# A change to a kernel

A Trainium2 kernel in raw Bass. Each change is traced through the code before it is run; then its result is given, and at the end why.

## The inputs

From the reference program:

~~~python
kernel_name = 'mk_dlrm_tower_d1_rec_r8_15f584'
~~~

The reference program's inputs, by name, type and shape:

~~~text
dense_ctx: float32 [512, 16]
ids: int32 [512, 32]
tbl_0: float32 [1000, 256]
tbl_1: float32 [12500, 256]
tbl_2: float32 [1250, 256]
tbl_3: float32 [1250, 256]
tbl_4: float32 [1250, 256]
tbl_5: float32 [1000, 256]
tbl_6: float32 [12500, 256]
tbl_7: float32 [12500, 256]
tbl_8: float32 [1000, 256]
tbl_9: float32 [1000, 256]
tbl_10: float32 [1250, 256]
tbl_11: float32 [1250, 256]
tbl_12: float32 [12500, 256]
tbl_13: float32 [1000, 256]
tbl_14: float32 [1250, 256]
tbl_15: float32 [12500, 256]
tbl_16: float32 [12500, 256]
tbl_17: float32 [1000, 256]
tbl_18: float32 [1250, 256]
tbl_19: float32 [1000, 256]
tbl_20: float32 [12500, 256]
tbl_21: float32 [12500, 256]
tbl_22: float32 [1000, 256]
tbl_23: float32 [1250, 256]
tbl_24: float32 [1250, 256]
tbl_25: float32 [1000, 256]
tbl_26: float32 [1250, 256]
tbl_27: float32 [1000, 256]
tbl_28: float32 [1000, 256]
tbl_29: float32 [1000, 256]
tbl_30: float32 [1000, 256]
tbl_31: float32 [1250, 256]
W_top1: float32 [512, 512]
b_top1: float32 [512]
W_top2: float32 [512, 256]
b_top2: float32 [256]
W_top3: float32 [256, 1]
~~~

## The kernel

This version passes the check below. Lines that stand in the diff are not repeated here, as marked.

~~~python
from contextlib import ExitStack
import numpy as np
import concourse.bass as bass
from concourse import mybir
F32 = mybir.dt.float32
F32R = mybir.dt.float32r
I32 = mybir.dt.int32
ALU = mybir.AluOpType
ACT = mybir.ActivationFunctionType
P = 128
Q = 32
QUADS = P // Q
N_FIELDS = 32
LOOKED_UP = 4, 8
PER_GATHER = 4
SAMPLES = P // PER_GATHER
GROUP = QUADS
GROUPS = SAMPLES // GROUP
HALF_BATCHES = 8
HALF = HALF_BATCHES * SAMPLES
GATHERS = [(N_FIELDS - n) // PER_GATHER for n in LOOKED_UP]
FILLS = [(n + 1) // 2 for n in GATHERS]
BLOCK = 128
# ... lines 24 to 51 stand in the diff
    B = out.shape[1]
    NB = B // BLOCK
    NM = NB * BATCHES
# ... lines 55 to 68 stand in the diff
        def sem(name):
            return ctx.enter_context(nc.semaphore(name))
        ids_sb = sb("ids_sb", [P, CHUNKS + 2 * NG], I32)
        chunk_rows_sb = ids_sb[:, 0:CHUNKS].bitcast(F32)
# ... lines 73 to 85 stand in the diff
        w1_sb = sb("w1_sb", [P, JJ, H1])
        w2_sb = sb("w2_sb", [P, N1, H2])
        w3_sb = sb("w3_sb", [P, N2])
        b1_sb = sb("b1_sb", [P, N1])
        b2_sb = sb("b2_sb", [P, N2])
# ... lines 91 to 109 stand in the diff
        biases_in = sem("biases_in")
        ident_zeroed = sem("ident_zeroed")
        ident_set = sem("ident_set")
        ids_ready = sem("ids_ready")
        high_ready = sem("high_ready")
        low_ready = sem("low_ready")
        one_hot_ready = sem("one_hot_ready")
        chunk_used = sem("chunk_used")
        found_kept = sem("found_kept")
        gathered = [sem(f"gathered{n}") for n in range(ROWS)]
        transposed = sem("transposed")
        xt_act = sem("xt_act")
        xt_dve = sem("xt_dve")
        kept_act = sem("kept_act")
        kept_dve = sem("kept_dve")
        dots_done = sem("dots_done")
        moved_act = sem("moved_act")
        moved_dve = sem("moved_dve")
        l1_done = sem("l1_done")
        h1_ready = sem("h1_ready")
        l2_done = sem("l2_done")
        h2_ready = sem("h2_ready")
        l3_done = sem("l3_done")
        y_ready = sem("y_ready")
        stored = sem("stored")
        def half_of(n):
            return n // HALF_BATCHES
        def first_fill(n):
            return sum(FILLS[half_of(m)] for m in range(n))
        def batch_fill(f):
            n = next(m for m in range(NM) if f < first_fill(m + 1))
            return n, f - first_fill(n)
        def fill_gathers(f):
            n, u = batch_fill(f)
# ... lines 144 to 150 stand in the diff
        def fill_parts(f):
# ... lines 152 to 173 stand in the diff
            b, at = v // UNIT, s * Q + v % UNIT * UNIT * GROUPS
            first, number = batches[0], len(batches)
            bank, u = dots_place(v * UNIT + first)
            for q in range(QUADS):
                skip = int(q == 0)
# ... lines 179 to 184 stand in the diff
            sp.dma_start(ids_sb[:], ids).then_inc(ids_in, 16)
# ... lines 186 to 222 stand in the diff
                load_dense(b)
            sp.wait_ge(y_ready, NB)
            sp.dma_start(out, y[:]).then_inc(stored, 16)
            sp.wait_ge(stored, 16)
        @block.gpsimd
        def _(pool):
            nc.gpsimd.memset(ident[:], 0.0).then_inc(ident_zeroed, 1)
            pool.wait_ge(ident_zeroed, 1)
            nc.gpsimd.affine_select(out=ident[:], in_=ident[:], compare_op=ALU.not_equal, fill=1.0, base=0,
                                    pattern=[[-1, P]], channel_multiplier=1).then_inc(ident_set, 1)
            pool.wait_ge(ids_ready, 1)
            for f in range(NF):
                if fill_gathers(f)[-1] >= ROWS:
                    pool.wait_ge(transposed, next(e for e in range(f) if fill_gathers(f)[-1] - ROWS in fill_gathers(e)) + 1)
                for i in fill_gathers(f):
                    nc.gpsimd.indirect_dma_start(
                        rows[:, i % ROWS, :], None, table, bass.IndirectOffsetOnAxis(ap=row_ids[:, i:i + 1], axis=0)
                    ).then_inc(gathered[i % ROWS], 16)
        @block.vector
        def _(dve):
            nc.vector.memset(pairs[0:Q, :, 0, :], 0.0).then_inc(no_pairs_zeroed, 1)
            dve.wait_ge(ids_in, 16)
# ... lines 245 to 269 stand in the diff
            def move(v, quads, batches=range(UNIT)):
                dve.wait_ge(dots_done, v * UNIT + batches[-1] + 1)
                if v % UNIT == 0 and v // UNIT >= 2:
                    dve.wait_ge(l1_done, N1 * (v // UNIT - 1))
                for s in quads:
                    for to, source in moves(v, s, batches):
                        done = nc.vector.tensor_copy(to, source)
# ... lines 277 to 320 stand in the diff
                    act.wait_ge(transposed, f + 1)
# ... lines 322 to 328 stand in the diff
            def move(v, quads, batches=range(UNIT)):
                act.wait_ge(dots_done, v * UNIT + batches[-1] + 1)
                if v % UNIT == 0 and v // UNIT >= 2:
                    act.wait_ge(l1_done, N1 * (v // UNIT - 1))
                for s in quads:
                    for to, source in moves(v, s, batches):
                        done = nc.scalar.copy(to, source)
                done.then_inc(moved_act, 1)
            def relu1(b, of, chunks):
                act.wait_ge(l1_done, b * N1 + chunks[-1] + 1)
                if b:
                    act.wait_ge(l2_done, b * N2)
                for k in chunks:
                    nc.scalar.activation(h1[:, k, :], of[k], ACT.Relu, bias=b1_sb[:, k:k + 1]).then_inc(h1_ready, 1)
            def relu2(b, of, chunks):
                act.wait_ge(l2_done, b * N2 + chunks[-1] + 1)
                for k in chunks:
                    nc.scalar.activation(h2[:, k, :], of[k], ACT.Relu, bias=b2_sb[:, k:k + 1]).then_inc(h2_ready, 1)
            def keep_y(b, of):
                act.wait_ge(l3_done, b + 1)
                nc.scalar.copy(y[:, b * BLOCK:(b + 1) * BLOCK], of).then_inc(y_ready, 1)
# ... lines 350 to 382 stand in the diff
                relu1(NB - 1, last_l1_ps, [k])
            relu2(NB - 1, last_l2_ps, range(N2 - 1))
            keep_y(NB - 1, last_l3_ps)
        @block.tensor
# ... lines 387 to 410 stand in the diff
                for t, i in enumerate(fill_gathers(f)):
# ... lines 412 to 421 stand in the diff
                    pe.wait_ge(xt_act, on_act)
                    if on_dve:
                        pe.wait_ge(xt_dve, on_dve)
                    if n % 2:
                        pe.wait_ge(kept_dve, n // 2 + 1)
                    else:
                        pe.wait_ge(kept_act, n // 2 + 1)
                    if n % UNIT == 0 and v >= 2 or n == NM - 1:
                        unit = v - 2 if n < NM - 1 else v - 1
                        pe.wait_ge(moved_act, unit + 1)
                        pe.wait_ge(moved_dve, unit + 1)
                bank, u = dots_place(n)
                for g in groups:
                    for c in range(DC):
                        for s in range(GROUP):
                            x = xt[:, n % KEEP, c, g * GROUP + s, :]
                            done = nc.tensor.matmul(dots_ps[bank][Q * s:Q * (s + 1), u, g, :], x, x,
                                                    start=(c == 0), stop=(c == DC - 1))
                if groups[-1] == GROUPS - 1:
                    done.then_inc(dots_done, 1)
            def layer1(b, n, columns, to):
                for j in columns:
                    done = nc.tensor.matmul(to, w1_sb[:, j, n * P:(n + 1) * P], pairs[:, b % 2, j, :],
                                            start=(j == 0), stop=(j == JJ - 1))
                if columns[-1] == JJ - 1:
                    done.then_inc(l1_done, 1)
            def pairs_complete(b):
                moved = UNIT * (b + 1) + (b == NB - 1)
                pe.wait_ge(moved_dve, moved)
                pe.wait_ge(moved_act, moved)
                pe.wait_ge(dense_in, 16 * (b + 1))
            def layer1_half(b, i):
                if i == 0:
# ... lines 455 to 462 stand in the diff
            def layer2(n, k, to):
                done = nc.tensor.matmul(to[n], w2_sb[:, k, n * P:(n + 1) * P], h1[:, k, :],
                                        start=(k == 0), stop=(k == N1 - 1))
                if k == N1 - 1:
                    done.then_inc(l2_done, 1)
            def layer3(b, to):
                pe.wait_ge(h2_ready, N2 * (b + 1))
                for k in range(N2):
# ... lines 471 to 510 stand in the diff
                        layer2(n, k - 1, last_l2_ps)
            layer3(b, last_l3_ps)
def kernel(**inputs):
    import concourse.bacc as bacc
    from concourse.bass_utils import run_bass_kernel_spmd
    a = {k: np.asarray(v) for k, v in inputs.items()}
    ids, dense = a["ids"], a["dense_ctx"]
    B, F = ids.shape
    nb, nm = B // BLOCK, B // SAMPLES
    tables = [a[f"tbl_{f}"] for f in range(F)]
    by_size = sorted(range(F), key=lambda f: -tables[f].shape[0])
    most, least = max(LOOKED_UP), min(LOOKED_UP)
    order = sorted(by_size[:F - most]) + sorted(by_size[F - most:F - least]) + sorted(by_size[F - least:])
    looked_up = order[F - least:] + order[F - most:F - least]
    samples = np.arange(B).reshape(nb, GROUP, BATCHES, GROUPS).transpose(0, 2, 3, 1).reshape(nm, SAMPLES)
    ids_m = ids[samples]
    gathered = order[:F - least]
    first_row = np.cumsum([0] + [tables[f].shape[0] for f in gathered[:-1]]).astype(np.int32)
    places = [(m, t * PER_GATHER) for m in range(nm) for t in range(GATHERS[m // HALF_BATCHES])]
    per_gather = np.stack([ids_m[m][:, gathered[t:t + PER_GATHER]].reshape(P) for m, t in places], axis=1)
    base = np.stack([np.tile(first_row[t:t + PER_GATHER], SAMPLES) for m, t in places], axis=1)
    chunks = 8
    n_rows = tables[looked_up[0]].shape[0]
    kr = P
    assert n_rows <= kr * chunks and all(tables[f].shape[0] == n_rows for f in looked_up)
    filled = [np.pad(tables[f], ((0, kr * chunks - n_rows), (0, 0))) for f in looked_up]
    chunk_rows = np.arange(kr * chunks, dtype=np.float32).reshape(kr, chunks)
    W1 = a["W_top1"]
    H1 = W1.shape[1]
    row_of = np.zeros((F, F), np.int64)
    iu, ju = np.triu_indices(F, k=1)
    row_of[iu, ju] = row_of[ju, iu] = np.arange(len(iu))
    i, j = np.nonzero(np.triu(np.ones((F, F), np.int64), k=1))
    w1 = np.zeros((QUADS, Q, JJ, H1), W1.dtype)
    w1[j // JJ, i, j % JJ] = W1[row_of[np.array(order)[i], np.array(order)[j]]]
    w1[0, 0:dense.shape[1], 0] = W1[len(iu):]
    arrays = {
        "table": np.concatenate([tables[f] for f in gathered], axis=0),
        "ids": np.concatenate([chunk_rows.view(np.int32), per_gather, base], axis=1),
        "small_tables": np.stack([t.reshape(kr, chunks, -1) for t in filled]),
        "small_ids": ids_m[:, :, looked_up].reshape(B, most).T[None],
        "dense": dense.T,
        "w1": w1.reshape(P, JJ, H1),
        "b1": a["b_top1"].reshape(-1, P).T,
        "w2": a["W_top2"].reshape(H1 // P, P, -1).transpose(1, 0, 2),
        "b2": a["b_top2"].reshape(-1, P).T,
        "w3": a["W_top3"].reshape(-1, P).T,
    }
    arrays = {k: np.ascontiguousarray(v) for k, v in arrays.items()}
    nc = bacc.Bacc("TRN2", target_bir_lowering=False, num_devices=1)
    args = [nc.dram_tensor(k, v.shape, mybir.dt.from_np(v.dtype), kind="ExternalInput").ap() for k, v in arrays.items()]
    args.append(nc.dram_tensor("out", (1, B), F32, kind="ExternalOutput").ap())
    build_tower(nc, *args)
    got = run_bass_kernel_spmd(nc, [arrays], core_ids=[0]).results[0]["out"]
    return got.reshape(B, 1)
~~~

## The check

Each version is built for the chip and then run in the instruction-level simulator with its race detector on. The run must end, and the outputs must be finite and agree with the reference within bounds. A version can fail by a data race, a semaphore race, a deadlock, NaN or inf, wrong values, a read of memory that it has not written, or a refusal by the build. The simulator fills memory that was never written with NaN and refuses most reads of bytes that still belong to an earlier tile.

## Change 1, to the kernel above

~~~diff
--- before.py
+++ after.py
@@ -24,28 +24,25 @@
 BATCHES = BLOCK // SAMPLES
 UNIT = 2
 JJ = N_FIELDS // QUADS
-KEEP = 5
+KEEP = 7
 ROWS = 28
-TABLES = 4
-VISIT_IDS = 4
+TABLES = 2
+TABLE_IDS = 4
 ONE_HOTS = 8
 AHEAD = 4
-DVE_QUADS = 3
 LAST_QUADS = range(2), range(2, QUADS)
-FILL_BEHIND = [2, 4, 6, 7, 9, 11, 13, 15]
-EARLY = len(FILL_BEHIND)
-TWOS_AT = [1, 2] * 10 + [1, 1]
-DOTS_AT = [*range(0, 24, 2), *range(24, 32), 33, 34, 36, 37, 39, 40, 42, 43, 45, 46]
-MOVES_AT = {7: 0, 15: 1, 23: 2, 28: 3, 32: 4, 38: 5, 44: 6}
-FIRST_HALF_AT = 47
-LAYER1_AT = {24: (0, [0]), 25: (0, [1, 2]), 26: (0, [3]), 27: (0, [4]), 28: (0, [5]), 29: (0, [6, 7]),
-             30: (1, [0]), 31: (1, [1]), 32: (1, [2]), 33: (1, [3]), 34: (1, [4]), 35: (1, [5, 6]), 36: (1, [7]),
-             40: (2, [0]), 41: (2, [1, 2, 3]), 42: (2, [4]), 43: (2, [5]), 44: (2, [6, 7])}
-RELU1_AT = {30: 0, 37: 1, 45: 2}
-LAYER2_AT = {32: 0, 38: 1, 46: 2}
-RELU2_AT = {33: 0, 39: 1, 47: 2}
-LAYER3_AT = {34: 0, 40: 1}
-KEEP_AT = {35: 0, 41: 1}
+FILLS_BEHIND = {2: (0, 1), 4: (2, 3), 6: (4, 5), 8: (6, 7), 10: (8, 9), 12: (10, 11), 14: (12, 13)}
+EARLY = 14
+ROUND_FILLS = 3
+LEAD_DOTS = [[0], [2], [4], [6], [8], [10], [13], [15], [17], [19], [21], [23], [25], [27, 28]]
+TRAIL_DOTS = [[1], [3], [5], [7], [9], [11, 12], [14], [16], [18], [20], [22], [24], [26], [29]]
+ROUNDS = len(LEAD_DOTS)
+TWOS_IN = [3, 3, 3, 3, 2, 2] + [0] * (ROUNDS - 6)
+LAYER1_IN = {5: (0, [0]), 6: (0, [1, 2, 3, 4]), 7: (0, [5, 6, 7]), 8: (1, [0, 1]), 9: (1, [2, 3, 4]),
+             10: (1, [5, 6, 7]), 12: (2, [0, 1, 2, 3]), 13: (2, [4, 5, 6, 7])}
+LAYER2_IN = {8: 0, 11: 1}
+LAYER3_IN = {9: 0, 12: 1}
+MOVES_IN = {2: 0, 4: 1, 6: 2, 7: 3, 9: 4, 11: 5, 13: 6}
 def build_tower(nc, table, ids, small_tables, small_ids, dense, w1, b1, w2, b2, w3, out):
     D = table.shape[1]
     DC = D // P
@@ -55,14 +52,12 @@
     H1, H2 = w1.shape[2], w2.shape[2]
     N1, N2 = H1 // P, H2 // P
     KR, CHUNKS = small_tables.shape[1:3]
-    VISITS = sum(LOOKED_UP)
-    TWOS = VISITS * CHUNKS // 2
+    TWOS = LOOKED_UP[1] * CHUNKS // 2
     FIRST_TWOS = LOOKED_UP[0] * CHUNKS // 2
     NG = sum(GATHERS) * HALF_BATCHES
     NF = sum(FILLS) * HALF_BATCHES
     assert DC == 2 and KR == P and N_FIELDS == Q and NM == 2 * HALF_BATCHES
-    assert LOOKED_UP[0] == TABLES and LOOKED_UP[1] == 2 * TABLES and FILL_BEHIND[-1] < FIRST_TWOS
-    assert sum(TWOS_AT) == TWOS - FIRST_TWOS and len(DOTS_AT) == 2 * (NM - 1)
+    assert sum(TWOS_IN) == TWOS - FIRST_TWOS and NF == EARLY + ROUNDS * ROUND_FILLS
     with ExitStack() as ctx:
         def sb(name, shape, dt=F32):
             return ctx.enter_context(nc.sbuf_tensor(name, shape, dt))
@@ -73,13 +68,13 @@
         gather_ids = ids_sb[:, CHUNKS:].rearrange("p (h i) -> p h i", h=2)
         row_ids = sb("row_ids", [P, NG], I32)
         ident = sb("ident", [P, P])
-        visit_ids_sb = sb("visit_ids_sb", [KR, VISIT_IDS, HALF], I32)
+        small_ids_sb = sb("small_ids_sb", [KR, TABLE_IDS, B], I32)
         with nc.sbuf_tensor("low", [KR, TABLES, CHUNKS, D], F32R) as low:
             pass
         small_sb = sb("small_sb", [KR, TABLES, CHUNKS, D])
         high = sb("high", [KR, TABLES, CHUNKS, D], F32R)
-        one_hot = sb("one_hot", [KR, ONE_HOTS, HALF], F32R)
-        kept = [sb(f"kept{h}", [P, DC, HALF, LOOKED_UP[h]]) for h in range(2)]
+        one_hot = sb("one_hot", [KR, ONE_HOTS, B], F32R)
+        kept = sb("kept", [P, DC, B, LOOKED_UP[1]])
         rows = sb("rows", [P, ROWS, D])
         xt = sb("xt", [P, KEEP, DC, SAMPLES, N_FIELDS])
         pairs = sb("pairs", [P, 2, JJ, BLOCK])
@@ -91,19 +86,19 @@
         h1 = sb("h1", [P, N1, BLOCK])
         h2 = sb("h2", [P, N2, BLOCK])
         y = sb("y", [1, B])
-        xt_ps = [ctx.enter_context(nc.psum_tensor(f"xt_ps{n}", [P, 512], F32)) for n in range(2)]
-        banks = [ctx.enter_context(nc.psum_tensor(f"bank{n}", [P, 512], F32)) for n in range(6)]
-        found_ps = [[bank[:, 0:HALF] for bank in banks[0:2]], [bank[:, 0:HALF] for bank in banks[2:4]]]
-        dots_ps = [bank[:].rearrange("p (u g j) -> p u g j", u=UNIT, g=GROUPS) for bank in banks[4:6]]
-        l1_ps = [[bank[:, n * BLOCK:(n + 1) * BLOCK] for n in range(N1)] for bank in banks[0:2]]
-        l2_ps = [banks[2][:, n * BLOCK:(n + 1) * BLOCK] for n in range(N2)]
-        l3_ps = banks[2][0:1, N2 * BLOCK:(N2 + 1) * BLOCK]
-        last_l1_ps = [bank[:, 0:BLOCK] for bank in (*xt_ps, banks[1], banks[3])]
-        last_l2_ps = [bank[:, 0:BLOCK] for bank in (banks[0], banks[5])]
-        last_l3_ps = banks[4][0:1, 0:BLOCK]
+        xt_ps = [ctx.enter_context(nc.psum_tensor(f"xt_ps{n}", [P, 512], F32)) for n in range(3)]
+        banks = [ctx.enter_context(nc.psum_tensor(f"bank{n}", [P, 512], F32)) for n in range(5)]
+        found_ps = banks[0:2]
+        dots_ps = [bank[:].rearrange("p (u g j) -> p u g j", u=UNIT, g=GROUPS) for bank in banks[2:4]]
+        l1_ps = [[bank[:, n * BLOCK:(n + 1) * BLOCK] for n in range(N1)] for bank in (banks[4], banks[0])]
+        l2_ps = [banks[1][:, n * BLOCK:(n + 1) * BLOCK] for n in range(N2)]
+        l3_ps = banks[1][0:1, N2 * BLOCK:(N2 + 1) * BLOCK]
+        last_l1_ps = [bank[:, 0:BLOCK] for bank in (*xt_ps, banks[0])]
+        last_l2_ps = [bank[:, 0:BLOCK] for bank in (banks[4], banks[3])]
+        last_l3_ps = banks[2][0:1, 0:BLOCK]
         ids_in = sem("ids_in")
         small_in = [[sem(f"small_in{k}_{c}") for c in range(0, CHUNKS, 2)] for k in range(TABLES)]
-        visit_ids_in = [sem(f"visit_ids_in{v}") for v in range(VISIT_IDS)]
+        small_ids_in = [sem(f"small_ids_in{k}") for k in range(TABLE_IDS)]
         no_pairs_zeroed = sem("no_pairs_zeroed")
         dense_in = sem("dense_in")
         weights_in = sem("weights_in")
@@ -144,7 +139,7 @@
             first = sum(GATHERS[half_of(m)] for m in range(n))
             return range(first + 2 * u, first + min(2 * u + 2, GATHERS[half_of(n)]))
         def by_dve(f):
-            return f >= EARLY and f % 2 == 1
+            return f >= EARLY and f % 3 == 0
         def moved_fills(f):
             on_dve = sum(by_dve(g) for g in range(f + 1))
             return f + 1 - on_dve, on_dve
@@ -152,22 +147,22 @@
             n, u = batch_fill(f)
             at, fields = 2 * PER_GATHER * u, PER_GATHER * len(fill_gathers(f))
             to = xt[:, n % KEEP, :, :, at:at + fields]
-            bank = xt_ps[f % 2][:, 0:DC * SAMPLES * fields]
+            bank = xt_ps[f % 3][:, 0:DC * SAMPLES * fields]
             return (to.rearrange("d c s (t f) -> d (c s) t f", f=PER_GATHER),
                     bank.rearrange("d (t r f) -> d r t f", r=DC * SAMPLES, f=PER_GATHER))
         def kept_parts(n):
-            h, at = half_of(n), n % HALF_BATCHES * SAMPLES
-            return xt[:, n % KEEP, :, :, N_FIELDS - LOOKED_UP[h]:], kept[h][:, :, at:at + SAMPLES, :]
-        def table_of(v):
-            return v if v < LOOKED_UP[0] else v - LOOKED_UP[0]
-        def new_two(two):
-            v = 2 * two // CHUNKS
-            if v < LOOKED_UP[0]:
-                return two
-            return two - FIRST_TWOS if table_of(v) >= LOOKED_UP[0] else None
-        def twos_at(at):
-            first = FIRST_TWOS + sum(TWOS_AT[:at])
-            return range(first, first + sum(TWOS_AT[at:at + 1]))
+            fields = LOOKED_UP[half_of(n)]
+            return (xt[:, n % KEEP, :, :, N_FIELDS - fields:],
+                    kept[:, :, n * SAMPLES:(n + 1) * SAMPLES, LOOKED_UP[1] - fields:])
+        def looked_up_for(k):
+            return slice(0, B) if k < LOOKED_UP[0] else slice(HALF, B)
+        def kept_at(k):
+            return (k - LOOKED_UP[0]) % LOOKED_UP[1]
+        def twos_in(r):
+            first = FIRST_TWOS + sum(TWOS_IN[:r])
+            return range(first, first + sum(TWOS_IN[r:r + 1]))
+        def fills_in(r):
+            return range(EARLY + r * ROUND_FILLS, EARLY + (r + 1) * ROUND_FILLS)
         def dots_place(n):
             return (n // UNIT % 2, n % UNIT) if n < NM - 1 else (0, 0)
         def moves(v, s, batches=range(UNIT)):
@@ -179,6 +174,10 @@
                 to = pairs[Q * q:Q * (q + 1), b % 2, skip:, at + first * GROUPS:at + (first + number) * GROUPS]
                 source = dots_ps[bank][Q * s:Q * (s + 1), u:u + number, :, q * JJ + skip:(q + 1) * JJ]
                 yield to.rearrange("i j (u g) -> i j u g", g=GROUPS), source.rearrange("i u g j -> i j u g")
+        def dve_quads(v):
+            return range(2 if v < 3 else 3)
+        def act_quads(v):
+            return range(len(dve_quads(v)), QUADS)
         block = ctx.enter_context(nc.Block())
         @block.sync
         def _(sp):
@@ -186,37 +185,27 @@
             def load_dense(b):
                 sp.dma_start(pairs[0:dense.shape[0], b % 2, 0, :],
                              dense[:, b * BLOCK:(b + 1) * BLOCK]).then_inc(dense_in, 16)
-            def load_visit_ids(v):
-                h, k = int(v >= LOOKED_UP[0]), table_of(v)
-                if v >= VISIT_IDS:
-                    sp.wait_ge(one_hot_ready, (v - VISIT_IDS + 1) * CHUNKS)
-                sp.dma_start(visit_ids_sb[:, v % VISIT_IDS, :],
-                             small_ids[:, k, h * HALF:(h + 1) * HALF].to_broadcast([KR, HALF])
-                             ).then_inc(visit_ids_in[v % VISIT_IDS], 16)
-            def load_table(k):
+            for k in range(LOOKED_UP[1]):
+                if k >= TABLE_IDS:
+                    sp.wait_ge(one_hot_ready, (k - TABLE_IDS + 1) * CHUNKS)
+                if k:
+                    of = looked_up_for(k)
+                    sp.dma_start(small_ids_sb[:, k % TABLE_IDS, of], small_ids[:, k, of].to_broadcast([KR, of.stop - of.start])
+                                 ).then_inc(small_ids_in[k % TABLE_IDS], 16)
                 for c in range(0, CHUNKS, 2):
                     if k >= TABLES:
-                        sp.wait_ge(chunk_used, k * CHUNKS + c + 2)
+                        sp.wait_ge(chunk_used, (k - TABLES) * CHUNKS + c + 2)
                     sp.dma_start(small_sb[:, k % TABLES, c:c + 2, :],
                                  small_tables[k][:, c:c + 2, :]).then_inc(small_in[k % TABLES][c // 2], 16)
-            for k in range(TABLES):
-                if k:
-                    load_visit_ids(k)
-                load_table(k)
-            for to, source in ((b1_sb, b1), (b2_sb, b2), (w3_sb, w3)):
-                sp.dma_start(to[:], source).then_inc(biases_in, 16)
-            sp.wait_ge(no_pairs_zeroed, 1)
-            load_dense(0)
-            load_dense(1)
-            for k in range(TABLES):
-                load_visit_ids(LOOKED_UP[0] + k)
-            for k in range(TABLES, 2 * TABLES):
-                load_table(k)
-                load_visit_ids(LOOKED_UP[0] + k)
-                if k == TABLES:
-                    for j in range(JJ):
-                        sp.dma_start(w1_sb[:, j, :], w1[:, j, :]).then_inc(weights_in, 16)
-                    sp.dma_start(w2_sb[:], w2).then_inc(weights_in, 16)
+                if k == 1:
+                    for to, source in ((b1_sb, b1), (b2_sb, b2), (w3_sb, w3)):
+                        sp.dma_start(to[:], source).then_inc(biases_in, 16)
+                    sp.wait_ge(no_pairs_zeroed, 1)
+                    load_dense(0)
+                    load_dense(1)
+            for j in range(JJ):
+                sp.dma_start(w1_sb[:, j, :], w1[:, j, :]).then_inc(weights_in, 16)
+            sp.dma_start(w2_sb[:], w2).then_inc(weights_in, 16)
             for b in range(2, NB):
                 sp.wait_ge(l1_done, N1 * (b - 1))
                 sp.wait_ge(dense_in, 16 * b)
@@ -245,25 +234,25 @@
             nc.vector.tensor_tensor(row_ids[:], gather_ids[:, 0, :], gather_ids[:, 1, :], ALU.add).then_inc(ids_ready, 1)
             def prepare(two):
                 for i in range(2 * two, 2 * two + 2):
-                    v, c = divmod(i, CHUNKS)
+                    k, c = divmod(i, CHUNKS)
                     if c == 0:
-                        dve.wait_ge(visit_ids_in[v % VISIT_IDS], 16 * (v // VISIT_IDS + 1))
+                        dve.wait_ge(small_ids_in[k % TABLE_IDS], 16 * (k // TABLE_IDS + 1))
                     if i >= ONE_HOTS:
                         dve.wait_ge(chunk_used, i - ONE_HOTS + 1)
-                    nc.vector.tensor_scalar(one_hot[:, i % ONE_HOTS, :], visit_ids_sb[:, v % VISIT_IDS, :],
+                    of = looked_up_for(k)
+                    nc.vector.tensor_scalar(one_hot[:, i % ONE_HOTS, of], small_ids_sb[:, k % TABLE_IDS, of],
                                             chunk_rows_sb[:, c:c + 1], None, ALU.is_equal).then_inc(one_hot_ready, 1)
-                if new_two(two) is not None:
-                    dve.wait_ge(high_ready, new_two(two) + 1)
-                    k = table_of(v) % TABLES
-                    nc.vector.tensor_tensor(low[:, k, c - 1:c + 1, :], small_sb[:, k, c - 1:c + 1, :],
-                                            high[:, k, c - 1:c + 1, :], ALU.subtract).then_inc(low_ready, 1)
+                dve.wait_ge(high_ready, two + 1)
+                k %= TABLES
+                nc.vector.tensor_tensor(low[:, k, c - 1:c + 1, :], small_sb[:, k, c - 1:c + 1, :],
+                                        high[:, k, c - 1:c + 1, :], ALU.subtract).then_inc(low_ready, 1)
             def take_xt(f):
                 if by_dve(f):
                     dve.wait_ge(transposed, f + 1)
                     nc.vector.tensor_copy(*fill_parts(f)).then_inc(xt_dve, 1)
             def take_kept(n):
                 if n % 2:
-                    dve.wait_ge(found_kept, sum(LOOKED_UP[:half_of(n) + 1]))
+                    dve.wait_ge(found_kept, LOOKED_UP[half_of(n)])
                     if n >= KEEP:
                         dve.wait_ge(dots_done, n - KEEP + 1)
                     nc.vector.tensor_copy(*kept_parts(n)).then_inc(kept_dve, 1)
@@ -277,44 +266,45 @@
                 done.then_inc(moved_dve, 1)
             for two in range(FIRST_TWOS):
                 prepare(two)
-            for two in twos_at(0):
+            for two in twos_in(0):
                 prepare(two)
-            for n in range(batch_fill(EARLY)[0]):
+            for n in range(2):
                 take_kept(n)
-            for at in range(NF - EARLY):
-                n, u = batch_fill(EARLY + at)
-                take_xt(EARLY + at)
-                for two in twos_at(at + 1):
+            for r in range(ROUNDS):
+                if r in MOVES_IN:
+                    move(MOVES_IN[r], dve_quads(MOVES_IN[r]))
+                for two in twos_in(r + 1):
                     prepare(two)
-                if u == 1:
-                    take_kept(n)
-                if at in MOVES_AT:
-                    move(MOVES_AT[at], range(DVE_QUADS))
-                if at == FIRST_HALF_AT:
-                    move(NM // UNIT - 1, range(DVE_QUADS), range(1))
+                take_kept(r + 2)
+                if r == ROUNDS - 1:
+                    move(NM // UNIT - 1, LAST_QUADS[0], range(1))
+                for f in fills_in(r):
+                    take_xt(f)
             move(NM // UNIT - 1, LAST_QUADS[0], range(1, UNIT))
             dve.wait_ge(biases_in, 48)
+            dve.wait_ge(l2_done, (NB - 1) * N2)
+            for k in range(N2):
+                nc.vector.tensor_scalar(h2[:, k, :], l2_ps[k], b2_sb[:, k:k + 1], 0.0,
+                                        ALU.add, ALU.max).then_inc(h2_ready, 1)
             dve.wait_ge(l2_done, NB * N2)
             nc.vector.tensor_scalar(h2[:, N2 - 1, :], last_l2_ps[N2 - 1], b2_sb[:, N2 - 1:N2], 0.0,
                                     ALU.add, ALU.max).then_inc(h2_ready, 1)
         @block.scalar
         def _(act):
-            act.dma_start(visit_ids_sb[:, 0, :],
-                          small_ids[:, 0, 0:HALF].to_broadcast([KR, HALF])).then_inc(visit_ids_in[0], 16)
+            act.dma_start(small_ids_sb[:, 0, :], small_ids[:, 0, :].to_broadcast([KR, B])).then_inc(small_ids_in[0], 16)
             def prepare(two):
-                if new_two(two) is not None:
-                    v, c = divmod(2 * two, CHUNKS)
-                    k = table_of(v)
+                if two < TWOS:
+                    k, c = divmod(2 * two, CHUNKS)
                     act.wait_ge(small_in[k % TABLES][c // 2], 16 * (k // TABLES + 1))
                     k %= TABLES
                     nc.scalar.copy(high[:, k, c:c + 2, :], small_sb[:, k, c:c + 2, :]).then_inc(high_ready, 1)
             def keep_found(two):
                 if 2 * (two + 1) % CHUNKS == 0:
-                    v, h = 2 * two // CHUNKS, int(two >= FIRST_TWOS)
-                    act.wait_ge(chunk_used, (v + 1) * CHUNKS)
-                    at = (table_of(v) - LOOKED_UP[0]) % LOOKED_UP[h]
+                    k = 2 * two // CHUNKS
+                    act.wait_ge(chunk_used, (k + 1) * CHUNKS)
+                    of = looked_up_for(k)
                     for c in range(DC):
-                        last = nc.scalar.copy(kept[h][:, c, :, at], found_ps[v % 2][c])
+                        last = nc.scalar.copy(kept[:, c, of, kept_at(k)], found_ps[c][:, of])
                     last.then_inc(found_kept, 1)
             def take_xt(f):
                 if not by_dve(f):
@@ -322,7 +312,7 @@
                     nc.scalar.copy(*fill_parts(f)).then_inc(xt_act, 1)
             def take_kept(n):
                 if n % 2 == 0:
-                    act.wait_ge(found_kept, sum(LOOKED_UP[:half_of(n) + 1]))
+                    act.wait_ge(found_kept, LOOKED_UP[half_of(n)])
                     if n >= KEEP:
                         act.wait_ge(dots_done, n - KEEP + 1)
                     nc.scalar.copy(*kept_parts(n)).then_inc(kept_act, 1)
@@ -350,33 +340,31 @@
             for two in range(AHEAD):
                 prepare(two)
             for two in range(FIRST_TWOS):
-                if two + AHEAD < FIRST_TWOS:
-                    prepare(two + AHEAD)
+                prepare(two + AHEAD)
                 keep_found(two)
-                if two in FILL_BEHIND:
-                    take_xt(FILL_BEHIND.index(two))
-            for n in range(batch_fill(EARLY)[0]):
+                for f in FILLS_BEHIND.get(two, ()):
+                    take_xt(f)
+            for n in range(2):
                 take_kept(n)
             act.wait_ge(biases_in, 48)
-            for at in range(NF - EARLY):
-                n, u = batch_fill(EARLY + at)
-                take_xt(EARLY + at)
-                for two in twos_at(at):
+            for r in range(ROUNDS):
+                if r in MOVES_IN:
+                    move(MOVES_IN[r], act_quads(MOVES_IN[r]))
+                for two in twos_in(r):
+                    prepare(two + AHEAD)
                     keep_found(two)
-                for two in twos_at(at + 2):
-                    prepare(two)
-                if u == 1:
-                    take_kept(n)
-                if at in RELU1_AT:
-                    relu1(RELU1_AT[at], l1_ps[RELU1_AT[at] % 2], range(N1))
-                if at in RELU2_AT:
-                    relu2(RELU2_AT[at], l2_ps, range(N2))
-                if at in KEEP_AT:
-                    keep_y(KEEP_AT[at], l3_ps)
-                if at in MOVES_AT:
-                    move(MOVES_AT[at], range(DVE_QUADS, QUADS))
-                if at == FIRST_HALF_AT:
-                    move(NM // UNIT - 1, range(DVE_QUADS, QUADS), range(1))
+                take_kept(r + 2)
+                if r in LAYER2_IN:
+                    relu2(LAYER2_IN[r], l2_ps, range(N2))
+                if r in LAYER3_IN:
+                    keep_y(LAYER3_IN[r], l3_ps)
+                if r in LAYER1_IN and LAYER1_IN[r][1][-1] == 2 * N1 - 1:
+                    b = LAYER1_IN[r][0]
+                    relu1(b, l1_ps[b % 2], range(N1))
+                if r == ROUNDS - 1:
+                    move(NM // UNIT - 1, LAST_QUADS[1], range(1))
+                for f in fills_in(r):
+                    take_xt(f)
             move(NM // UNIT - 1, LAST_QUADS[1], range(1, UNIT))
             keep_y(NB - 2, l3_ps)
             for k in range(N1):
@@ -387,24 +375,25 @@
         def _(pe):
             def look_up(two):
                 for i in range(2 * two, 2 * two + 2):
-                    v, c = divmod(i, CHUNKS)
-                    if c == 0 and v >= 2:
-                        pe.wait_ge(found_kept, v - 1)
+                    k, c = divmod(i, CHUNKS)
+                    if c == 0 and k:
+                        pe.wait_ge(found_kept, k)
                     pe.wait_ge(one_hot_ready, i + 1)
-                    if i % 2 == 0 and new_two(two) is not None:
-                        pe.wait_ge(high_ready, new_two(two) + 1)
-                        pe.wait_ge(low_ready, new_two(two) + 1)
+                    if i % 2 == 0:
+                        pe.wait_ge(high_ready, two + 1)
+                        pe.wait_ge(low_ready, two + 1)
+                    of = looked_up_for(k)
                     for part in (high, low):
                         for d in range(DC):
                             last = nc.tensor.matmul(
-                                found_ps[v % 2][d], part[:, table_of(v) % TABLES, c, d * P:(d + 1) * P],
-                                one_hot[:, i % ONE_HOTS, :],
+                                found_ps[d][:, of], part[:, k % TABLES, c, d * P:(d + 1) * P],
+                                one_hot[:, i % ONE_HOTS, of],
                                 start=(c == 0 and part is high), stop=(c == CHUNKS - 1 and part is low))
                     last.then_inc(chunk_used, 1)
             def fill(f):
-                if f >= 2:
-                    on_act, on_dve = moved_fills(f - 2)
-                    if by_dve(f - 2):
+                if f >= 3:
+                    on_act, on_dve = moved_fills(f - 3)
+                    if by_dve(f - 3):
                         pe.wait_ge(xt_dve, on_dve)
                     else:
                         pe.wait_ge(xt_act, on_act)
@@ -412,10 +401,12 @@
                     pe.wait_ge(gathered[i % ROWS], 16 * (i // ROWS + 1))
                     for c in range(DC):
                         at = (DC * t + c) * P
-                        last = nc.tensor.transpose(xt_ps[f % 2][:, at:at + P],
+                        last = nc.tensor.transpose(xt_ps[f % 3][:, at:at + P],
                                                    rows[:, i % ROWS, c * P:(c + 1) * P], ident[:])
                 last.then_inc(transposed, 1)
-            def dots(n, groups):
+            def dots(half):
+                n, h = divmod(half, 2)
+                groups = range(h * GROUPS // 2, (h + 1) * GROUPS // 2)
                 v = n // UNIT
                 if groups[0] == 0:
                     on_act, on_dve = moved_fills(first_fill(n + 1) - 1)
@@ -455,8 +446,8 @@
                     pairs_complete(b)
                     if b == 0:
                         pe.wait_ge(weights_in, 16 * (JJ + 1))
-                    if b < 2:
-                        pe.wait_ge(found_kept, VISITS)
+                    if b == 1:
+                        pe.wait_ge(found_kept, LOOKED_UP[1])
                     if b >= 2:
                         pe.wait_ge(h1_ready, N1 * (b - 1))
                 layer1(b, i // 2, range(i % 2 * JJ // 2, (i % 2 + 1) * JJ // 2), l1_ps[b % 2][i // 2])
@@ -471,40 +462,45 @@
                     last = nc.tensor.matmul(to, w3_sb[:, k:k + 1], h2[:, k, :], start=(k == 0), stop=(k == N2 - 1))
                 last.then_inc(l3_done, 1)
             pe.wait_ge(ident_set, 1)
+            def layer2_of(b):
+                pe.wait_ge(h1_ready, N1 * (b + 1))
+                if b:
+                    pe.wait_ge(y_ready, b)
+                for n in range(N2):
+                    for k in range(N1):
+                        layer2(n, k, l2_ps)
             for two in range(FIRST_TWOS):
                 look_up(two)
-                if two in FILL_BEHIND:
-                    fill(FILL_BEHIND.index(two))
-            for at in range(NF - EARLY):
-                fill(EARLY + at)
-                for two in twos_at(at):
+                for f in FILLS_BEHIND.get(two, ()):
+                    fill(f)
+            for r in range(ROUNDS):
+                for half in LEAD_DOTS[r]:
+                    dots(half)
+                for two in twos_in(r):
                     look_up(two)
-                if at in DOTS_AT:
-                    n, h = divmod(DOTS_AT.index(at), 2)
-                    dots(n, range(h * GROUPS // 2, (h + 1) * GROUPS // 2))
-                if at in LAYER2_AT:
-                    b = LAYER2_AT[at]
-                    pe.wait_ge(h1_ready, N1 * (b + 1))
-                    if b:
-                        pe.wait_ge(y_ready, b)
-                    for n in range(N2):
-                        for k in range(N1):
-                            layer2(n, k, l2_ps)
-                if at in LAYER3_AT:
-                    layer3(LAYER3_AT[at], l3_ps)
-                if at in LAYER1_AT:
-                    b, halves = LAYER1_AT[at]
+                if r in LAYER2_IN:
+                    layer2_of(LAYER2_IN[r])
+                if r in LAYER3_IN:
+                    layer3(LAYER3_IN[r], l3_ps)
+                if r in LAYER1_IN:
+                    b, halves = LAYER1_IN[r]
                     for i in halves:
                         layer1_half(b, i)
+                for half in TRAIL_DOTS[r]:
+                    dots(half)
+                for f in fills_in(r):
+                    fill(f)
             b = NB - 1
-            dots(NM - 1, range(GROUPS))
-            layer3(b - 1, l3_ps)
+            for half in (2 * NM - 2, 2 * NM - 1):
+                dots(half)
+            layer2_of(b - 1)
             pairs_complete(b)
             pe.wait_ge(h1_ready, N1 * b)
-            pe.wait_ge(y_ready, b)
             for k in range(N1 + 1):
                 if k < N1:
                     layer1(b, k, range(JJ), last_l1_ps[k])
+                if k == 2:
+                    layer3(b - 1, l3_ps)
                 if k:
                     pe.wait_ge(h1_ready, b * N1 + k)
                     for n in range(N2):
~~~

### Trace

1. The diff, hunk by hunk.
 - Constants: KEEP 7, TABLES 2, a round schedule (ROUNDS 14, ROUND_FILLS 3) replaces the `*_AT` tables.
 - Allocations: `small_ids_sb`, `one_hot` widened to B, one `kept`, `xt` with 7 slots, `small_sb`/`high` halved.
 - PSUM: three `xt_ps` banks and five `banks`; `found_ps`, `l1_ps`, `l2_ps`, `last_*` remapped.
 - Helpers: `by_dve`, `fill_parts`, `kept_parts`, `dve_quads`.
 - Sync: one loop over 8 tables, then weights.
 - Vector: rounds, plus `h2` for batch block NB-2 at the tail.
 - Scalar: rounds; the tail keeps `keep_y(NB - 2, l3_ps)` ahead of the last `relu1` calls.
 - Tensor: rounds, `layer2_of`, and `layer3(b - 1)` moved into the last loop at `k == 2`.

2. Schedule counts. GATHERS = [7, 6], FILLS = [4, 3], so NF = 56 = 14 + 14·3. TWOS = 32, FIRST_TWOS = 16, and TWOS_IN sums to 16. LEAD_DOTS and TRAIL_DOTS each hold 14 lists and together name halves 0 to 29; 30 and 31 follow the rounds. The asserts hold.

3. Does SBUF still fit? Sizes inferred from `DC == 2`, N1 = 4, N2 = 2, B = 512, in bytes per partition: ids 864, row_ids 416, ident 512, small_ids 8192, small_sb 16384, high 16384, one_hot 16384, kept 32768, rows 28672, xt 57344, pairs 8192, w1 16384, w2 4096, w3 and biases 32, h1 2048, h2 1024, y 2048. The sum is 211744. The Trainium skill (SBUF) gives about 208 KiB usable, 212992 bytes. That leaves a little over 1,000 bytes, so the sum fits narrowly. PSUM uses 3 + 5 = 8 banks.

4. Table ring. Is `small_sb[k % 2]` overwritten while in use? The load waits `chunk_used >= (k - TABLES) * CHUNKS + c + 2`: table 2, c = 0 needs 2; table 7, c = 6 needs 48. Matmuls on `low` and `high` of that pair are then complete, and the `high` copy follows through `small_in`. Ids slot 0 is reloaded for table 4 after `one_hot_ready >= 8`. Both close.

5. Can the lookups stall? ACT runs `prepare(two + AHEAD)` before `keep_found(two)`. At two = 4 it copies from table 2, whose load on SP needs chunk_used 2, which look_up(0) supplies. At two = 19 (round 1) `keep_found` needs chunk_used 40, supplied by look_up(19) in that round. DVE in round 1 prepares 24, needing high_ready 25 (ACT prepares 23 to 25 there) and chunk_used 42 (look_up(20)). PE look_up(20) waits `found_kept >= 5`, which ACT gives after look_up(19). No cycle.

6. Is `found_ps` overwritten early? `if c == 0 and k: pe.wait_ge(found_kept, k)` holds each table until the previous copy finishes. A 512-column fp32 output is exactly one bank. Bank 0 becomes `l1_ps[1]` behind `found_kept >= 8` at b = 1. Bank 1 becomes `l2_ps` in round 8 behind h1_ready 4; relu1(0) runs in round 7, after ACT itself waited found_kept 8 in take_kept(8) of round 6. Ordered.

7. Fills and `xt`. `fill(f)` waits for move f-3, matching three banks; `by_dve` is f % 3 == 0 from 15. Slot reuse: batch 7's first fill is 28 (round 4), and dots(0) ended in round 0. Batch 15's first fill is 53 (round 13), and dots(8) ended in round 8. `take_xt` runs after `transposed`; the Trainium skill (PSUM) says matmuls complete in program order, so the older dots are done. `take_kept(15)` waits dots_done 9, which holds.

8. Do the dots find their inputs? dots(7) starts in round 6's trail; its last fill 31 is in round 5 and take_kept(7) in round 5. dots(14) starts in round 13's lead; fill 52 and take_kept(14) are in round 12. Units: half 28 needs moved 6, given by move 5 in round 11. Move 6 in round 13 needs dots_done 14, given by half 27, issued before half 28. dots(15) needs moved 7, given by move 6. This closes.

9. Concurrent moves of one dots bank read quads 0..1 or 0..2 on DVE and the rest on ACT, so the quadrants differ. pairs_complete(3) asks for 9: seven moves plus two for unit 7. The last banks were all drained: xt_ps by dots(15)'s waits, banks[0] and banks[4] by h1_ready 12, banks[2] and banks[3] by moved 9.

10. Rounds 8 to 13 for the layers. relu1(0) is in round 7, layer2_of(0) in 8, relu2(0) in 8, layer3(0) and keep_y(0) in 9. relu1(1) is in 10, layer2_of(1) in 11, layer3(1) and keep_y(1) in 12, relu1(2) in 13. After the rounds l3_done is 2 and h1_ready is 12.

11. The tail on PE. layer2_of(2) waits h1_ready 12 and y_ready 2; both hold. DVE then waits l2_done 6 and raises h2_ready to 6, in the same operand form as the existing last `tensor_scalar`. The loop with b = 3 then runs. At k = 0: layer1(3, 0), l1_done 13. At k = 1: layer1(3, 1), l1_done 14, then `if k: pe.wait_ge(h1_ready, b * N1 + k)` asks for 13. `if k == 2: layer3(b - 1, l3_ps)` lies one trip later.

12. Who raises h1_ready to 13? Only `relu1` increments it, and relu1(3, last_l1_ps, [0]) stands in ACT's final loop, after `keep_y(NB - 2, l3_ps)`. That call begins `act.wait_ge(l3_done, b + 1)`, which is 3. Can l3_done reach 3 otherwise? Only `layer3` increments it: b = 0 and 1 in LAYER3_IN, b = 2 at k == 2, and b = 3 after the loop. So ACT waits for PE's trip k = 2 while PE in trip k = 1 waits for ACT. Before the change, `layer3(b - 1, l3_ps)` stood ahead of the loop.

13. Weighing. Ring, bank and slot suspicions all closed, and the space fits narrowly. The cycle of step 12 depends on no timing: PE stops at h1_ready 13 and ACT at l3_done 3 on every schedule. The forecast is a deadlock at the tail, after all rounds have run.

Verdict before the run: it deadlocks (chance of passing: 2 in 100).

### Result

The version deadlocked.

~~~text
DeadlockException: Deadlock detected!
simulate(): machine quiescent with 42 timeline(s) still parked — deadlock:
  core 0 I-1146: parked on SemWait { wait: SyncWait { sync_type: semaphore, id: 165, ant_name: Some("l3_done"), wait_mode: sem_ge_imm, wait_value: Some(3), wait_reg: None }, receive_overhead_ns: 8 }
  core 0 I-142: parked on SemWait { wait: SyncWait { sync_type: semaphore, id: 166, ant_name: Some("y_ready"), wait_mode: sem_ge_imm, wait_value: Some(4), wait_reg: None }, receive_overhead_ns: 0 }
  core 0 I-3169: parked on SemWait { wait: SyncWait { sync_type: semaphore, id: 162, ant_name: Some("h1_ready"), wait_mode: sem_ge_imm, wait_value: Some(13), wait_reg: None }, receive_overhead_ns: 29 }
[cut]
~~~

## Trying a fix

Step 12 found it. I-1146 is ACT's `keep_y(NB - 2, l3_ps)` at `l3_done` 3, I-3169 is PE's trip k = 1 at `h1_ready` 13, and I-142 is SP's final `y_ready` 4. `layer3(b - 1, l3_ps)` must precede PE's wait. The message is cut.

~~~diff
--- before.py
+++ after.py
@@ -500,5 +500,5 @@
                 if k < N1:
                     layer1(b, k, range(JJ), last_l1_ps[k])
-                if k == 2:
+                if k == 1:
                     layer3(b - 1, l3_ps)
                 if k:
~~~

At k = 1 `layer3` now precedes the wait for `h1_ready` 13 and still follows two `layer1` calls. It needs `h2_ready` 6, which DVE raises after `l2_done` 6 from `layer2_of(2)`, without the last `relu1`. ACT then passes `l3_done` 3. The later writes of `h2` wait for `l2_done` 7 and 8, both after `layer3(2)`. Counts and space stay unchanged. The remaining risk is a race or wrong values that the deadlock hid; a pass is likely. Chance of passing: 88 in 100.

The patched version passed the check.

The pass confirms that the tail ends and that no race or wrong value hid behind the deadlock; the patched version was not run on a chip. The patch cures the fault. Of the change it gives up one trip: `layer3` no longer follows `layer1` at k = 2. The first try's "must precede PE's wait" is too strong: ACT's `keep_y(NB - 2, l3_ps)` could instead move behind `relu1` of k = 0.

## Why change 1 failed

The rule is read from the code: a wait can end only if the increments it counts do not themselves wait for what stands behind it on the same engine.

In the older kernel the same `keep_y` line was safe because `layer3(b - 1, l3_ps)` stood before the loop.

The code settles that a chip would hang too (not run). The hang page of the Trainium skill names unsatisfiable waits as a cause.

The trace in hindsight. The forecast was right, by the right cause. Steps 11 and 12 decided it, and they hold. Recounted: NF 56, the two dots lists 0 to 29, SBUF 211744 bytes against about 208 KiB, `chunk_used` 48 for the last table load, `moved` 9, `l1_done` 14 at k = 1, `h2_ready` 6. The result also settles step 3's doubt, since the program was built. The space, ring and bank findings of steps 3 to 9 fit the patched version, which changes nothing there.

To carry over. When a producer is moved later, into a loop that waits on another engine, check what that engine waits for ahead of the increment the loop needs; here the consumer of the moved `layer3` still stood before the `relu1` calls.
